# A change to a kernel

A Trainium2 kernel in raw Bass for eight cores. Each change is traced through the code before it is run; then its result is given, and at the end why.

## The inputs

From the reference program:

~~~python
kernel_name = 'mk_seq_postln_d1_jaxref_1024_e2bbf3'
def setup_inputs(seed: int = 0):
    np.random.seed(seed)
    _w = jnp.asarray
    def _L0_attn_setup():
        import jax, jax.numpy as jnp
        import numpy as np
        B, T, E, H = (1, 2048, 1024, 16)
        HD = E // H
        key = jax.random.key(seed)
        ks = jax.random.split(key, 8)
        s = 0.02
        mk = lambda k, sh: jax.random.normal(k, sh, jnp.float32) * s
        return {'x': jax.random.normal(ks[0], (B, T, E), jnp.float32), 'wq': mk(ks[1], (E, E)), 'bq': jnp.zeros((E,), jnp.float32), 'wk': mk(ks[2], (E, E)), 'bk': jnp.zeros((E,), jnp.float32), 'wv': mk(ks[3], (E, E)), 'bv': jnp.zeros((E,), jnp.float32), 'wg': mk(ks[4], (E, E)), 'bg': jnp.zeros((E,), jnp.float32), 'wo': mk(ks[5], (E, E)), 'bo': jnp.zeros((E,), jnp.float32), 'wd': mk(ks[6], (H, E)), 'bd': jnp.zeros((H,), jnp.float32), 'gamma': jnp.ones((E,), jnp.float32), 'beta': jnp.zeros((E,), jnp.float32)}
    _L0_attn_in = _L0_attn_setup()
    def _L0_ffn_setup():
        import jax, jax.numpy as jnp
        import numpy as np
        B, K, D = (128, 32, 1024)
        E = 32
        H = int(D * 0.25)
        def _rsqrt_uniform(key, shape, d):
            bound = d ** (-0.5)
            return jax.random.uniform(key, shape, jnp.float32, -bound, bound)
        key = jax.random.key(seed)
        ks = jax.random.split(key, 7)
        return {'x': jax.random.normal(ks[0], (B, K, D), jnp.float32), 'router_w': _rsqrt_uniform(ks[1], (E, D), D), 'router_b': _rsqrt_uniform(ks[2], (E,), D), 'weights1': _rsqrt_uniform(ks[3], (E, D, H), H), 'bias1': _rsqrt_uniform(ks[4], (E, H), H), 'weights2': _rsqrt_uniform(ks[5], (E, H, D), D), 'bias2': _rsqrt_uniform(ks[6], (E, D), D)}
    _L0_ffn_in = _L0_ffn_setup()
    _d = {
        "L0_attn_x": _L0_attn_in["x"],
        "L0_attn_wq": _L0_attn_in["wq"],
        "L0_attn_bq": _L0_attn_in["bq"],
        "L0_attn_wk": _L0_attn_in["wk"],
        "L0_attn_bk": _L0_attn_in["bk"],
        "L0_attn_wv": _L0_attn_in["wv"],
        "L0_attn_bv": _L0_attn_in["bv"],
        "L0_attn_wg": _L0_attn_in["wg"],
        "L0_attn_bg": _L0_attn_in["bg"],
        "L0_attn_wo": _L0_attn_in["wo"],
        "L0_attn_bo": _L0_attn_in["bo"],
        "L0_attn_wd": _L0_attn_in["wd"],
        "L0_attn_bd": _L0_attn_in["bd"],
        "L0_attn_gamma": _L0_attn_in["gamma"],
        "L0_attn_beta": _L0_attn_in["beta"],
        "L0_ffn_router_w": _L0_ffn_in["router_w"],
        "L0_ffn_router_b": _L0_ffn_in["router_b"],
        "L0_ffn_weights1": _L0_ffn_in["weights1"],
        "L0_ffn_bias1": _L0_ffn_in["bias1"],
        "L0_ffn_weights2": _L0_ffn_in["weights2"],
        "L0_ffn_bias2": _L0_ffn_in["bias2"],
    }
    _x0 = _d["L0_attn_x"]
    _d["L0_attn_x"] = jax.random.normal(jax.random.fold_in(jax.random.key(seed), 1), (8, 4096, 1024), dtype=_x0.dtype)
    del _x0
    return _d
~~~

## The kernel

This version passes the check below. Parts that the changes do not touch are left out, as marked.

~~~python
import math
import numpy as np
import concourse.bass as bass
import concourse.mybir as mybir
from concourse.bass_utils import run_bass_kernel_spmd
from concourse.bass import IndirectOffsetOnAxis
F32 = mybir.dt.float32
BF16 = mybir.dt.bfloat16
AF = mybir.ActivationFunctionType
ALU = mybir.AluOpType
AXX = mybir.AxisListType.X
D = 1024
H = 16
HD = 64
NE = 32
HF = 256
# ... lines 17 to 19 left out
SPE = 256
RP = 1028
# ... lines 22 to 179 left out
def host_constants(T):
    c = {}
    c["cIdent"] = np.eye(128, dtype=np.float32)
# ... lines 183 to 195 left out
    c["cJ"] = np.broadcast_to(np.arange(512, dtype=np.float32), (128, 512)).copy()
# ... lines 197 to 203 left out
    c["cEx"] = np.broadcast_to(ex, (128, 16)).copy()
# ... lines 205 to 212 left out
    c["cOnesB"] = np.ones((128, 128), dtype=np.float32)
    c["cRevE"] = np.broadcast_to(NE - np.arange(NE, dtype=np.float32), (128, NE)).copy()
    c["cIdF"] = np.eye(16, dtype=np.float32)
    c["cSc"] = np.broadcast_to(np.array([-5.0 * LN2C, 1e-5],
# ... lines 217 to 219 left out
CONST_SPECS = {
    "cIdent": (lambda T: [128, 128], BF16),
# ... lines 222 to 232 left out
    "cOnesB": (lambda T: [128, 128], BF16),
# ... lines 234 to 243 left out
    def take(self, shape, dt, align=None):
        n = int(np.prod(shape[1:]))
        if align:
            self.off = (self.off + align - 1) // align * align
        if dt in (F32, mybir.dt.int32, mybir.dt.uint32):
            if self.off % 2:
                self.off += 1
            n *= 2
        v = self.t[:shape[0], self.off:self.off + n]
        self.off += n
        assert self.off <= self.n, f"carve overflow {self.off} > {self.n}"
        if dt in (F32, mybir.dt.int32, mybir.dt.uint32):
            v = v.bitcast(dt)
        if len(shape) == 3:
            v = v.rearrange("p (a b) -> p a b", a=shape[1], b=shape[2])
        elif len(shape) == 4:
            v = v.rearrange("p (a b c) -> p a b c", a=shape[1], b=shape[2],
                            c=shape[3])
        return v
def build_program(T=4096, detect_races=True):
    nc = bass.Bass("TRN2", target_bir_lowering=False,
                   detect_race_conditions=detect_races)
    NTB = T // 512
    NQ4 = T // 1024
    NTC = T // 128
# ... lines 269 to 273 left out
    for b in ["bq", "bk", "bv", "bg", "bo", "gamma", "beta"]:
# ... lines 275 to 277 left out
    ap["rw"] = nc.dram_tensor("rw", [NE, D], F32, kind="ExternalInput").ap()
    ap["rb"] = nc.dram_tensor("rb", [NE], F32, kind="ExternalInput").ap()
    ap["w1"] = nc.dram_tensor("w1", [NE, D, HF], F32, kind="ExternalInput").ap()
    ap["b1"] = nc.dram_tensor("b1", [NE, HF], F32, kind="ExternalInput").ap()
    ap["w2"] = nc.dram_tensor("w2", [NE, HF, D], F32, kind="ExternalInput").ap()
    ap["b2"] = nc.dram_tensor("b2", [NE, D], F32, kind="ExternalInput").ap()
# ... lines 284 to 286 left out
    sc = {}
    sc["rw"] = nc.dram_tensor("rw_bf", [NE, D], BF16, kind="Internal").ap()
    sc["w1"] = nc.dram_tensor("w1_bf", [NE, D, HF], BF16, kind="Internal").ap()
    sc["w2"] = nc.dram_tensor("w2_bf", [NE, HF, D], BF16, kind="Internal").ap()
    sc["x"] = nc.dram_tensor("x_bf", [T, D], BF16, kind="Internal").ap()
    sc["b2"] = nc.dram_tensor("b2_bf", [NE, D], BF16, kind="Internal").ap()
    sc["gt"] = nc.dram_tensor("gt_sc", [D, T], BF16, kind="Internal").ap()
    sc["ot"] = nc.dram_tensor("ot_sc", [D, T], BF16, kind="Internal").ap()
    sc["xs"] = nc.dram_tensor("xs_sc", [NE * SPE + T, RP], BF16, kind="Internal").ap()
    from contextlib import ExitStack
    es = ExitStack()
    def sb(name, shape, dt):
        return es.enter_context(nc.sbuf_tensor(name, shape, dt))
    MEMN = 103936
    mem = sb("mem", [128, MEMN], BF16)
    cb = {}
    for name, (shfn, dt) in CONST_SPECS.items():
        if name in STREAMED_CONSTS:
            continue
        cb[name] = sb(name + "_s", shfn(T), dt)
# ... lines 307 to 313 stand in the diff
    gsum = sb("gsum", [128, 8, T // 512], F32)
    gsq = sb("gsq", [128, 8, T // 512], F32)
    gnsc = sb("gnsc", [128, 8], F32)
    gnbi = sb("gnbi", [128, 8], F32)
    smal = sb("smal", [128, 64], F32)
    NCONST = 16 * (len(cb) + 11)
    def sem(name):
        return es.enter_context(nc.semaphore(name))
    nc.const_aps.register(F32, -5.0 * LN2C, cb["cSc"][:, 0:1])
    nc.const_aps.register(F32, 1e-5, cb["cSc"][:, 1:2])
    NPR = H // 2
    plan = Plan(NPR, NTB)
    NT = plan.nt
    PER = NT // NPR
    TILES, ENTS, SEGS = plan.tiles, plan.entries, plan.segs
    esF = ExitStack()
    cv = Carver(mem, MEMN)
# ... lines 331 to 368 left out
    xsum = cv.take([128, 8, NTB], F32)
# ... lines 370 to 386 left out
    Sp = [esF.enter_context(nc.psum_tensor(f"S{i}", [128, 1024], F32)) for i in range(2)]
    od = esF.enter_context(nc.psum_tensor("od", [128, 1024], F32))
# ... lines 389 to 397 left out
    s_ffn = sem("ffn_staged")
# ... lines 399 to 447 left out
    UNITS = NPR * NTB
    XLAST = max(plan.turn[k] for k in plan.order if k[0] in ("K", "Q", "V", "G")) + 1
    U7 = UNITS - NTB
# ... lines 451 to 455 left out
    def norm_act(e, i):
        a, b = PARTS[i]
        e.wait_ge(s_gnv, i + 1)
        e.activation(out=gnl[:, a:b], in_=gnv[:, a:b], func=AF.Ln, bias=1e-5, scale=1.0
# ... lines 460 to 462 left out
    def gate(e, key):
# ... lines 464 to 467 left out
        e.activation(out=egt[:, :], in_=rg[k % 2][:, :], func=AF.Tanh,
                     bias=hbg[:, key[1]:key[1] + 1], scale=0.5).then_inc(s_ge, 1)
    with nc.Block("blkF") as blk:
        @blk.gpsimd
        def _(e):
# ... lines 473 to 480 left out
            def scale_v(p, tb):
# ... lines 482 to 484 left out
                e.tensor_tensor(vh[:, p % 2, 4 * tb:4 * tb + 4, :]
# ... lines 486 to 490 left out
                                .broadcast_to([128, 4, 2, 64]), ALU.mult).then_inc(s_vh, 1)
            def ffn(k):
                e_, cc = divmod(k, 10)
                if cc < 8:
                    e.dma_start(out=sc["w1"][e_, :, :].rearrange("(p c) f -> c p f", c=8)[cc],
                                in_=ap["w1"][e_, 128 * cc:128 * (cc + 1), :],
                                allow_slow_non_contiguous=True).then_inc(s_ffn, 16)
                else:
                    cc -= 8
                    e.dma_start(out=sc["w2"][e_, :, :].rearrange("(p c) f -> c p f", c=2)[cc],
                                in_=ap["w2"][e_, 128 * cc:128 * (cc + 1), :],
                                allow_slow_non_contiguous=True).then_inc(s_ffn, 16)
            NFF = 10 * NE
            NZ = (NE * SPE + T) // 128
            NX = T // 256
            e.memset(ztile[:, 0:1024], 0.0).then_inc(s_zt, 1)
            e.memset(ztile[:, 1024:1026].bitcast(mybir.dt.uint32), NOID).then_inc(s_zt, 1)
            e.memset(ztile[:, 1026:1028].bitcast(F32), -1.0).then_inc(s_zt, 1)
            e.dma_start(out=wdr[:, :], in_=ap["wd"][:, :]).then_inc(s_wd, 16)
            e.wait_ge(s_zt, 3)
            load_rows(0)
            load_rows(1)
            for tb in range(NTB):
                if tb >= 2:
                    e.wait_ge(s_xtr, 8 * (tb - 1))
                for ts_ in range(4):
                    r0 = 512 * tb + 128 * ts_
                    e.dma_start(out=xrow[:, tb % 2, ts_, :], in_=ap["x"][r0:r0 + 128, :]
                                ).then_inc(s_x[tb % 2], 16)
                if tb == 1:
# ... lines 521 to 528 stand in the diff
            load_rows(4)
            done, late = 0, len(plan.order) - EARLY - 120
            for i, key in enumerate(plan.order[EARLY:]):
                if key[0] in ("W", "O") and WNO[key] + 2 < len(WSEQ):
                    load_rows(WNO[key] + 2)
                elif key[0] == "V":
                    scale_v(key[1], key[2])
                while done < min(NFF + NZ + NX, (NFF + NZ + NX) * (i + 1) // late):
                    if done < NFF:
                        ffn(done)
                    elif done < NFF + NX:
                        r0 = 256 * (done - NFF)
                        e.dma_start(out=sc["x"][r0:r0 + 256, :], in_=ap["x"][r0:r0 + 256, :]
                                    ).then_inc(s_ffn, 16)
                    else:
                        z = done - NFF - NX
# ... lines 545 to 551 stand in the diff
            for name in cb:
                e.dma_start(out=cb[name][...], in_=ap[name][...]).then_inc(s_const, 16)
                nconst += 16
            for b in ["bq", "bk", "bv", "bg", "gamma", "beta"]:
                e.dma_start(out=pp[b][:, :], in_=ap[b].rearrange("(c p) -> p c", p=128),
                            allow_slow_non_contiguous=True).then_inc(s_const, 16)
                nconst += 16
            e.dma_start(out=bd_pp[:, :], in_=ap["bd"].rearrange("(p o) -> p o", o=1),
                        allow_slow_non_contiguous=True).then_inc(s_const, 16)
            for dst, name in ((cj5, "cJ"), (ckq, "cKQ"), (ckc, "cKC"), (cex, "cEx")):
                e.dma_start(out=dst[:, :], in_=ap[name][:, :]).then_inc(s_const, 16)
            nconst += 80
            assert nconst == NCONST
            e.dma_start(out=b1_pp[:, :, :], in_=ap["b1"].rearrange("e (h p) -> p e h", p=128),
                        allow_slow_non_contiguous=True).then_inc(s_b1, 16)
            def load_cs(g):
                if g >= 2:
                    e.wait_ge(s_kv, 2 * (g - 1))
                tb = g % NTB
# ... lines 571 to 574 left out
            def store_o(u):
                p, qt = divmod(u, NTB)
                e.wait_ge(s_on, u + 1)
                e.dma_start(out=sc["ot"][128 * p:128 * (p + 1), 512 * qt:512 * (qt + 1)],
# ... lines 579 to 581 left out
            for key in plan.order:
                if key[0] == "QR" and 8 * key[1] + key[2] + 2 < UNITS:
                    load_cs(8 * key[1] + key[2] + 2)
                elif key[0] == "G":
# ... lines 586 to 588 left out
                    e.dma_start(out=sc["gt"][128 * p:128 * (p + 1), 512 * tb:512 * (tb + 1)],
# ... lines 590 to 592 left out
                elif key == ("N", 0, 0):
# ... lines 594 to 598 left out
                    for j in range(NIT + 4):
# ... lines 600 to 602 left out
                        if j < NIT:
                            e.dma_start(out=ogb[:, j % 4, 0, :],
                                        in_=sc["ot"][128 * c:128 * (c + 1), q0:q0 + 1024]
                                        ).then_inc(s_ogl[j % 4], 16)
                        e.dma_start(out=ogb[:, j % 4, 1, :],
                                    in_=sc["gt"][128 * c:128 * (c + 1), q0:q0 + 1024]
# ... lines 609 to 613 left out
        def _(e):
# ... lines 615 to 617 left out
            def chunk(key, c):
# ... lines 619 to 623 left out
                if kind in ("W", "O"):
# ... lines 625 to 627 left out
                    for dc in range(4 * c, 4 * c + 4):
                        mm = e.transpose(rgb[k % 2][:, 128 * dc:128 * (dc + 1)],
                                         wrow[:, i % 2, 128 * dc:128 * (dc + 1)],
                                         cb["cIdent"][:, :])
                elif kind in ("K", "Q", "G"):
# ... lines 633 to 635 left out
                    mm = e.matmul(bank[:, :], wT[:, w, c, :], xT[:, c, 512 * tb:512 * (tb + 1)],
                                  start=(c == 0), stop=(c == 7))
                elif kind == "N":
                    a, b = PARTS[tb]
                    e.wait_ge(s_gns, tb + 1)
                    mm = e.matmul(bank[:, 0:2 * (b - a)], cb["cBlk"][:, :], gnr[:, :, a:b],
                                  start=True, stop=True)
                elif kind in ("KR", "QR"):
                    e.wait_ge(s_ring, plan.turn[kind[0], p, tb] + 1)
                    mm = e.matmul(bank[:, :], cb["cPerm"][:, :], qts[:, "KQ".index(kind[0]), :],
                                  start=True, stop=True)
                else:
# ... lines 648 to 650 left out
                    for dc in range(8):
                        mm = e.matmul(bank[:, 128 * c:128 * (c + 1)], xT[:, dc, t0:t0 + 128],
                                      wT[:, 2, dc, :], start=(dc == 0), stop=(dc == 7))
                if c == plan.chunks(key) - 1:
                    mm.then_inc(s_grp, 1)
# ... lines 656 to 660 left out
            def x_transposes(tb):
                e.wait_ge(s_x[tb % 2], 64 * (tb // 2 + 1))
                for dc in range(8):
# ... lines 664 to 666 left out
                    for ts_ in range(4):
                        mm = e.transpose(Spb[i % 4][:, 128 * ts_:128 * (ts_ + 1)],
                                         xrow[:, tb % 2, ts_, 128 * dc:128 * (dc + 1)],
                                         cb["cIdent"][:, :])
                    mm.then_inc(s_xtr, 1)
# ... lines 672 to 674 left out
            for tb in range(NTB):
                if tb + 1 < NTB:
# ... lines 677 to 682 left out
            for dc in range(8):
                mm = e.transpose(od[:, :].bitcast(BF16)[:, 16 * dc:16 * (dc + 1)],
                                 wdr[:, 128 * dc:128 * (dc + 1)], cb["cIdent"][0:16, 0:16])
            mm.then_inc(s_dp, 1)
            e.wait_ge(s_dv, 3)
            for dc in range(8):
                mm = e.matmul(od[0:16, 512:513], wdT[:, dc, :], xmb[:, dc:dc + 1],
                              start=(dc == 0), stop=(dc == 7))
            mm.then_inc(s_dp, 1)
            e.wait_ge(s_dv, 8)
            e.matmul(od[:, 0:16], on16[:, :], ldg[:, :], start=True, stop=True).then_inc(s_dp, 1)
            def entry_o(x):
# ... lines 695 to 698 left out
                mm = None
                for h in range(2):
                    mm = e.matmul(od[64 * h:64 * h + 64, c0:c1],
# ... lines 702 to 705 left out
                return mm
            def entry_d(x, quad, h, start, zero=False):
# ... lines 708 to 711 left out
                elif kind == 0:
                    st = cb["cOnesB"][:, 0:32]
                else:
                    st = wbf[:, 2 * p + h, kt:kt + 1].broadcast_to([128, 32])
# ... lines 716 to 724 left out
            for n in range(plan.nit):
                if n < NT:
# ... lines 727 to 731 left out
                    for h in range(2):
                        mm = e.matmul(Sp[n % 2][:, 512 * h:512 * (h + 1)],
# ... lines 734 to 736 left out
                    mm.then_inc(s_S, 1)
# ... lines 738 to 752 left out
                if plan.rows[n]:
# ... lines 754 to 757 left out
                    while x < x1:
                        if x + 1 < x1 and whole(x) and whole(x + 1):
                            for h in range(2):
                                entry_d(x, 0, h, x == s["first"])
                                mm = entry_d(x + 1, 1, h, not odd_open)
                            odd_open = True
                            x += 2
                        else:
                            for h in range(2):
                                mm = entry_d(x, 0, h, x == s["first"])
                            x += 1
                    if x1 - 1 == s["last"]:
                        if not odd_open:
                            for h in range(2):
                                mm = entry_d(s["first"], 1, h, True, zero=True)
                        mm.then_inc(s_seg, 1)
                if plan.sel_at[n]:
# ... lines 775 to 781 left out
                    e.matmul(rg[k % 2][:, :], cb["cSel"][:, :], dbf[:, :], start=True, stop=True
# ... lines 783 to 790 left out
        def _(e):
            for tb in range(NTB):
# ... lines 793 to 800 left out
            e.activation(out=dch[:, 4:5], in_=dch[:, 3:4], func=AF.Exp, bias=-5.0 * LN2C,
# ... lines 802 to 828 left out
        def _(e):
            def rope(p, tb, isq, dst):
# ... lines 831 to 844 left out
                e.tensor_tensor(dst[:, p % 2, 512 * tb:512 * (tb + 1)], rt1[:, :], rt2[:, :],
# ... lines 846 to 900 left out
            def read_segment(sg):
# ... lines 902 to 926 left out
                elif qt < 4:
# ... lines 928 to 934 left out
                    e.scalar_tensor_tensor(a2, a2, col, ejt[:, :].rearrange("p (o q) -> p o q", o=1)
                                           .broadcast_to([128, 2, 512]), ALU.mult, ALU.mult
# ... lines 937 to 955 left out
            def divide(u):
                p, qt = divmod(u, 8)
                e.wait_ge(s_rc, 4 * u + 4)
                if u >= U7:
                    dst = og[:, NPR - 1, 512 * qt:512 * (qt + 1)]
                    e.wait_ge(s_grp, XLAST)
                else:
                    dst = onb[:, u % 2, :]
# ... lines 964 to 966 left out
                e.scalar_tensor_tensor(dst, oacc[:, u % 2, 0:512], 1.0,
# ... lines 968 to 972 left out
                e.scalar_tensor_tensor(sqj[:, :], dst, 1.0, dst,
                                       ALU.mult, ALU.mult, accum_out=gsq[:, p, qt:qt + 1]
                                       ).then_inc(s_sqd, 1)
            def norm_sums(i):
                a, b = PARTS[i]
                bv = pp["bv"][:, a:b]
                e.wait_ge(s_sqd, NTB * b)
# ... lines 980 to 1005 left out
            def gated(j):
                c, q0 = j // 4, 1024 * (j % 4)
                dst = og[:, c, q0:q0 + 1024]
                own = j < NIT
                o = ogb[:, j % 4, 0, :] if own else dst
# ... lines 1011 to 1019 left out
                e.tensor_tensor(dst, o, ogb[:, j % 4, 1, :], ALU.mult).then_inc(s_ogm, 1)
# ... lines 1021 to 1031 left out
            e.wait_ge(s_xev, 8 * NTB)
# ... lines 1033 to 1045 left out
            e.tensor_scalar(ldg[:, :], cb["cIdF"][0:16, 0:16], dch[:, 6:7], None, ALU.mult
# ... lines 1047 to 1050 left out
            e.tensor_tensor(wcol[:, :, :],
                            ckc[:, :].rearrange("p (o k) -> p o k", o=1).broadcast_to([128, H, NKT]),
                            ldB[:, :].rearrange("p (h o) -> p h o", o=1).broadcast_to([128, H, NKT]),
# ... lines 1054 to 1061 left out
            e.tensor_tensor(ctab[:, :, :],
                            cex[:, :].rearrange("p (o k) -> p o k", o=1).broadcast_to([128, NPR, 16]),
                            ldp[:, :].rearrange("p (h o) -> p h o", o=1).broadcast_to([128, NPR, 16]),
# ... lines 1065 to 1098 left out
                    gated(OG_AT[n])
            norm_factors(1)
            for j in range(NIT, NIT + 4):
                gated(j)
    esF.close()
    esC = ExitStack()
    U32 = mybir.dt.uint32
    NXB = 4
    x0 = 8 * T + 4 * T
    x2v = mem[:, x0:x0 + NTC * RP].rearrange("p (t d) -> p t d", d=RP)
    cv = Carver(mem, MEMN)
    cv.off = x0 + NTC * RP
    xr = cv.take([128, 4, 1024], BF16)
    sln = cv.take([128, 3, 1024], F32)
# ... lines 1113 to 1120 stand in the diff
    lst = cv.take([128, 7, NTC], F32)
    mstat = cv.take([128, 16], F32)
    ssum = cv.take([128, 2, 2], F32)
    ssq = cv.take([128, 2, 2], F32)
    msk = cv.take([128, 32, NE], BF16)
    run = cv.take([128, 33, NE], BF16)
    rt_mx = cv.take([128, 8], F32)
    rt_eq = cv.take([128, 8, NE], F32)
    rt_val = cv.take([128, 8, NE], F32)
    rt_m = cv.take([128, 8], F32)
    rt_tmp = cv.take([128, 8, NE], F32)
    rt_r = cv.take([128, 8], F32)
    rt_e = cv.take([128, 8], F32)
    rt_ov = cv.take([128, 8], F32)
# ... lines 1135 to 1137 left out
    cvx = Carver(mem[:, x0:x0 + NTC * RP], NTC * RP)
# ... lines 1139 to 1144 left out
    WB = ([wsp[:, i, :, :] for i in (2, 3)]
          + [og[:, :, 512 * k:512 * (k + 1)] for k in range(NTB)]
          + [wsp[:, i, :, :] for i in (0, 1)])
    NWB = len(WB)
    def w1v(n):
        return WB[n % NWB][:, 0:4, :].rearrange("p c (o f) -> p c o f", o=2)
    def w2v(n):
        return WB[n % NWB][:, 4:8, :]
    pt = [esC.enter_context(nc.psum_tensor(f"pt{i}", [128, 1024], BF16)) for i in range(2)]
    ph = [esC.enter_context(nc.psum_tensor(f"ph{i}", [128, 512], F32)) for i in range(2)]
    pz = [esC.enter_context(nc.psum_tensor(f"pz{i}", [128, 1024], F32)) for i in range(2)]
    x2id = x2v[:, :, 1024:1026].bitcast(U32)
    x2ex = x2v[:, :, 1026:1028].bitcast(F32)
    BAT = [(0, 8), (8, 16), (16, 24), (24, 28), (28, 32)]
    RD0 = [1]
    for (t0, t1) in BAT:
# ... lines 1161 to 1167 stand in the diff
    s_lsq = sem("ln1_squared")
    s_lva = sem("ln1_variance_step")
    s_lsd = sem("ln1_deviation")
    s_lrs = sem("ln1_factors_step")
    s_x2 = sem("x2_normalised")
    s_tid = sem("token_ids_written")
    s_x2t = sem("x2T_transposed")
    s_x2e = sem("x2T_evacuated")
    s_lgt = sem("logits_done")
    s_rank = sem("ranks_done")
    s_rd = sem("router_step")
    s_cnt = sem("counts_pe")
# ... lines 1180 to 1186 stand in the diff
    s_w1 = sem("w1_done")
    s_h = sem("h_relu")
    s_w2 = sem("w2_done")
    s_s1 = sem("y_plus_x")
    s_idc = sem("ids_copied")
    s_sq = sem("ln2_squared")
    s_va = sem("ln2_variance_step")
    s_sd = sem("ln2_deviation")
    s_rs = sem("ln2_factors_step")
    s_nm = sem("ln2_normalised")
    s_os = [sem(f"out_scattered{i}") for i in range(4)]
    nmean = mstat[:, 0:4].rearrange("p (a b) -> p a b", a=2)
    nvar = mstat[:, 4:8].rearrange("p (a b) -> p a b", a=2)
    nstd = mstat[:, 8:12].rearrange("p (a b) -> p a b", a=2)
    nbia = mstat[:, 12:16].rearrange("p (a b) -> p a b", a=2)
    nrst = smal[:, 0:4].rearrange("p (a b) -> p a b", a=2)
    def load_w(e, n):
        q = n % NWB
        if n >= NWB:
            e.wait_ge(s_w1, 2 * (n - NWB) + 2)
        e.dma_start(out=w1v(n), in_=sc["w1"][n, :, :].rearrange("(p c o) f -> p c o f", c=4, o=2)
                    ).then_inc(s_w1l[q], 16)
        if n >= NWB:
            e.wait_ge(s_w2, 2 * (n - NWB) + 2)
        e.dma_start(out=w2v(n),
                    in_=sc["w2"][n, :, :].rearrange("(p k) (h f) -> p (k h) f", k=2, h=2)
                    ).then_inc(s_w2l[q], 16)
    def load_x(e, n):
        if n >= NXB:
            e.wait_ge(s_s1, 2 * (n - NXB) + 2)
            e.wait_ge(s_idc, n - NXB + 1)
        e.dma_start(out=xsr[:, n % NXB, :, :],
                    in_=sc["xs"][SPE * n:SPE * (n + 1), :].rearrange("(b p) d -> p b d", p=128)
                    ).then_inc(s_xsl[n % NXB], 16)
    with nc.Block("blkT") as blk:
        @blk.sync
        def _(e):
            for t in range(NTC):
                if t >= 4:
                    e.wait_ge(s_res, t - 3)
                e.dma_start(out=xr[:, t % 4, :], in_=sc["x"][128 * t:128 * (t + 1), :]
                            ).then_inc(s_xr[t % 4], 16)
                if t == 3:
                    load_w(e, 0)
# ... lines 1231 to 1244 stand in the diff
                if n + NWB < NE:
                    load_w(e, n + NWB)
            for i in range(4):
                e.wait_ge(s_xr[i], 16 * (NTC // 4))
            for i in range(4):
# ... lines 1250 to 1259 stand in the diff
                          ).then_inc(s_tid, 1)
            e.wait_ge(s_tid, 1)
            for b, (t0, t1) in enumerate(BAT):
                e.wait_ge(s_rd, RD0[b + 1])
                for t in range(t0, t1):
                    e.indirect_dma_start(sc["xs"][:, :],
                                         IndirectOffsetOnAxis(idxall[:, t:t + 1], 0),
                                         x2v[:, t, :], None).then_inc(s_scat, 16)
            for m in range(NE):
                for b in range(2):
                    k = 2 * m + b
                    e.wait_ge(s_nm, k + 1)
                    e.wait_ge(s_idc, m + 1)
                    e.indirect_dma_start(out[:, :],
                                         IndirectOffsetOnAxis(ids[:, 2 * (m % NXB) + b:2 * (m % NXB) + b + 1], 0),
                                         oout[:, k % 4, :], None, bounds_check=last_row,
                                         oob_is_err=False).then_inc(s_os[k % 4], 16)
            for i in range(4):
                e.wait_ge(s_os[i], 16 * (2 * NE // 4))
        @blk.tensor
        def _(e):
            def project(t):
                if t >= 2:
                    e.wait_ge(s_res, t - 1)
                for c in range(8):
                    for nh in range(2):
                        e.matmul(pz[t % 2][:, 512 * nh:512 * (nh + 1)],
# ... lines 1287 to 1296 stand in the diff
                if t >= 2:
                    e.wait_ge(s_x2e, t - 1)
                for dc in range(8):
                    mm = e.transpose(pt[t % 2][:, 128 * dc:128 * (dc + 1)],
                                     x2v[:, t, 128 * dc:128 * (dc + 1)], cb["cIdent"][:, :])
                mm.then_inc(s_x2t, 1)
            def logits(t):
                b = [t0 <= t < t1 for (t0, t1) in BAT].index(True)
                if t == 0:
                    e.wait_ge(s_rw, 128)
                if t == BAT[b][0] and b >= 2:
                    e.wait_ge(s_rd, RD0[b - 1])
                e.wait_ge(s_x2e, t + 1)
                i = t - BAT[b][0]
# ... lines 1311 to 1318 stand in the diff
                e.wait_ge(s_rd, RD0[b] + 5 + t1 - t0)
                e.matmul(dst, cb["cLTs"][:, :], msk[:, t0:t1, :], start=True, stop=False)
                e.matmul(dst, cb["cOnesB"][:, :], run[:, t0:t1, :], start=False, stop=True
                         ).then_inc(s_rank, 1)
            def xst_group(n, g):
                i = 2 * n + g
                if i >= 2:
                    e.wait_ge(s_xse, i - 1)
                for dc in range(8):
                    mm = e.transpose(pt[g][:, 128 * dc:128 * (dc + 1)],
                                     xsr[:, n % NXB, g, 128 * dc:128 * (dc + 1)],
                                     cb["cIdent"][:, :])
                mm.then_inc(s_xst, 1)
# ... lines 1332 to 1339 stand in the diff
                    for kc in range(2):
                        for nh in range(2):
                            e.matmul(pz[b][:, 512 * nh:512 * (nh + 1)],
                                     hts[:, m % 2, 256 * kc + 128 * b:256 * kc + 128 * (b + 1)],
                                     w2v(m)[:, 2 * kc + nh, :],
# ... lines 1345 to 1352 stand in the diff
                if s < NTC:
                    project(s)
                if 0 <= s - 3 < NTC:
                    x2_transposes(s - 3)
# ... lines 1357 to 1363 stand in the diff
            e.matmul(pz[0][:, 0:NE], cb["cOnesB"][:, :], run[:, 32, :],
                     start=True, stop=True).then_inc(s_cnt, 1)
            for n in range(NE):
                if n == 0:
                    e.wait_ge(s_xsl[0], 16)
                    xst_group(0, 0)
                    xst_group(0, 1)
                if n + 1 < NE:
                    e.wait_ge(s_xsl[(n + 1) % NXB], 16 * ((n + 1) // NXB + 1))
                    xst_group(n + 1, 0)
                    xst_group(n + 1, 1)
                e.wait_ge(s_xse, 2 * n + 2)
                e.wait_ge(s_w1l[n % NWB], 16 * (n // NWB + 1))
                if n >= 2:
                    e.wait_ge(s_h, 2 * (n - 1))
                for hh in range(2):
                    for dc in range(8):
                        mm = e.matmul(ph[n % 2][:, 256 * hh:256 * (hh + 1)],
                                      w1v(n)[:, dc // 2, dc % 2, 128 * hh:128 * (hh + 1)],
                                      xst[:, n % 2, dc, :], start=(dc == 0), stop=(dc == 7))
                    mm.then_inc(s_w1, 1)
# ... lines 1385 to 1390 left out
        def _(e):
            for dc in range(8):
                e.dma_start(out=rwt[:, dc, :], in_=sc["rw"][:, 128 * dc:128 * (dc + 1)],
# ... lines 1394 to 1400 left out
            def deviation1(t):
                e.wait_ge(s_lva, 2 * t + 2)
                e.activation(out=lst[:, 4, t:t + 1], in_=lst[:, 3, t:t + 1], func=AF.Sqrt,
                             bias=1e-5, scale=-1.0).then_inc(s_lsd, 1)
            def normalise1(t):
                e.wait_ge(s_lrs, 2 * t + 2)
                e.activation(out=x2v[:, t, 0:1024], in_=sln[:, t % 3, :], func=AF.Identity,
                             bias=lst[:, 6, t:t + 1], scale=lst[:, 5, t:t + 1]).then_inc(s_x2, 1)
            for s in range(NTC + 2):
                if s < NTC:
                    square1(s)
                if 0 <= s - 1 < NTC:
                    deviation1(s - 1)
                if 0 <= s - 2 < NTC:
# ... lines 1415 to 1425 left out
            def deviation(m):
# ... lines 1427 to 1429 left out
                e.activation(out=nstd[:, m % 2, :], in_=nvar[:, m % 2, :], func=AF.Sqrt,
                             bias=1e-5, scale=-1.0).then_inc(s_sd, 1)
            def normalise(m, b):
# ... lines 1433 to 1436 left out
                e.activation(out=oout[:, k % 4, :], in_=s1t[:, k % 4, :], func=AF.Identity,
                             bias=nbia[:, m % 2, b:b + 1], scale=nrst[:, m % 2, b:b + 1]
                             ).then_inc(s_nm, 1)
            for n in range(NE + 2):
                if n < NE:
# ... lines 1442 to 1444 left out
                    for hh in range(2):
                        e.activation(out=hts[:, n % 2, 256 * hh:256 * (hh + 1)],
                                     in_=ph[n % 2][:, 256 * hh:256 * (hh + 1)], func=AF.Relu,
                                     bias=b1_pp[:, n, hh:hh + 1], scale=1.0).then_inc(s_h, 1)
# ... lines 1449 to 1459 left out
        def _(e):
            def residual(t):
                e.wait_ge(s_op, t + 1)
                e.wait_ge(s_xr[t % 4], 16 * (t // 4 + 1))
                if t >= 3:
                    e.wait_ge(s_x2, t - 2)
                e.scalar_tensor_tensor(sln[:, t % 3, :], pz[t % 2][:, :], 1.0, xr[:, t % 4, :],
                                       ALU.mult, ALU.add, accum_out=lst[:, 0, t:t + 1]
                                       ).then_inc(s_res, 1)
# ... lines 1469 to 1483 left out
            def evac(t):
                e.wait_ge(s_x2t, t + 1)
                if t >= 2:
                    e.wait_ge(s_lgt, t - 1)
                e.tensor_copy(xt2[:, t % 2, :, :].rearrange("p a b -> p (a b)"), pt[t % 2][:, :]
                              ).then_inc(s_x2e, 1)
            def rev(n):
                return (cb["cRevE"][:, :].rearrange("p (o k) -> p o k", o=1)
                        .broadcast_to([128, n, NE]))
            def wide(v, n):
                return v.rearrange("p (t o) -> p t o", o=1).broadcast_to([128, n, NE])
            def masks(b):
                t0, t1 = BAT[b]
                n, r = t1 - t0, RD0[b]
                lg = ph[b % 2][:, 0:32 * n].rearrange("p (t k) -> p t k", k=NE)
                e.wait_ge(s_lgt, t1)
# ... lines 1500 to 1510 left out
                e.tensor_tensor(msk[:, t0:t1, :], rev(n), wide(rt_m[:, 0:n], n),
                                ALU.is_equal).then_inc(s_rd, 1)
                for t in range(t0, t1):
# ... lines 1514 to 1516 left out
            def slots(b):
                t0, t1 = BAT[b]
                n = t1 - t0
# ... lines 1520 to 1522 left out
                e.tensor_tensor(rt_tmp[:, 0:n, :], rk, msk[:, t0:t1, :], ALU.mult
# ... lines 1524 to 1529 left out
                e.tensor_copy(x2ex[:, t0:t1, :],
# ... lines 1531 to 1536 left out
                e.scalar_tensor_tensor(rt_df[:, 0:n], cb["cPCM"][:, t0:t1],
# ... lines 1538 to 1543 left out
                e.tensor_tensor(idxall[:, t0:t1], rt_sl[:, 0:n], rt_df[:, 0:n],
                                ALU.add).then_inc(s_rd, 1)
            def xevac(n):
                for g in range(2):
                    e.wait_ge(s_xst, 2 * n + g + 1)
                    if n >= 2 and g == 0:
                        e.wait_ge(s_w1, 2 * (n - 1))
                    e.tensor_copy(xst[:, n % 2, :, 128 * g:128 * (g + 1)],
                                  pt[g][:, :].rearrange("p (a b) -> p a b", a=8)
                                  ).then_inc(s_xse, 1)
            def summed(m, b):
                k = 2 * m + b
                e.wait_ge(s_w2, k + 1)
                if k >= 4:
                    e.wait_ge(s_nm, k - 3)
                e.scalar_tensor_tensor(s1t[:, k % 4, :], pz[b][:, :], 0.0,
                                       xsr[:, m % NXB, b, 0:1024], ALU.max, ALU.add,
# ... lines 1561 to 1578 stand in the diff
            e.wait_ge(s_rd, RD0[-1] + 1)
            e.tensor_copy(cnt_i[:, :], rt_c[:, :]).then_inc(s_rd, 1)
            xevac(0)
            for n in range(NE + 2):
                if n + 1 < NE:
                    xevac(n + 1)
                if n >= 2:
                    m = n - 2
                    e.wait_ge(s_sq, 2 * m + 2)
                    e.wait_ge(s_va, 3 * m + 2)
                    e.tensor_tensor(nvar[:, m % 2, :], nvar[:, m % 2, :], ssq[:, m % 2, :],
                                    ALU.subtract).then_inc(s_va, 1)
                if 1 <= n <= NE:
                    m = n - 1
# ... lines 1593 to 1647 left out
    with nc.Block("blkG") as blk:
        @blk.sync
        def _(e):
            over = e.value_load(cnt_i[0:1, 0:1])
            with e.If(over > SPE):
                e.sem_inc(g_free, 1)
                e.sem_inc(g_wf, 1)
                with e.Fori(0, T // 128) as i:
                    e.wait_ge(g_free, 1)
                    e.sem_inc(g_free, -1)
                    e.dma_start(out=xg, in_=sc["xs"][bass.ds(i * 128 + NE * SPE, 128), :]
                                ).then_inc(g_ld, 16)
                    with e.Fori(0, NE) as n:
                        e.wait_ge(g_wf, 1)
                        e.sem_inc(g_wf, -1)
                        e.dma_start(out=w1v(0),
                                    in_=sc["w1"][bass.ds(n, 1), :, :].rearrange(
                                        "o (p c z) f -> p (o c) z f", c=4, z=2)).then_inc(g_lw, 16)
# ... lines 1666 to 1672 stand in the diff
                                    ).then_inc(g_lw, 16)
        @blk.tensor
        def _(e):
            over = e.value_load(cnt_i[0:1, 0:1])
            with e.If(over > SPE):
                with e.Fori(0, T // 128) as i:
                    e.wait_ge(g_ld, 16)
                    e.sem_inc(g_ld, -16)
                    for dc in range(8):
                        mm = e.transpose(pt[0][:, 128 * dc:128 * (dc + 1)],
                                         xg[:, 128 * dc:128 * (dc + 1)], cb["cIdent"][:, :])
                    mm.then_inc(g_t, 1)
                    e.wait_ge(g_te, 1)
                    e.sem_inc(g_te, -1)
                    with e.Fori(0, NE) as n:
                        e.wait_ge(g_lw, 64)
                        e.sem_inc(g_lw, -64)
                        for hh in range(2):
                            for dc in range(8):
                                mm = e.matmul(ph[0][:, 128 * hh:128 * (hh + 1)],
                                              w1v(0)[:, dc // 2, dc % 2, 128 * hh:128 * (hh + 1)],
                                              xgT[:, dc, :], start=(dc == 0), stop=(dc == 7))
                        mm.then_inc(g_w1, 1)
                        e.wait_ge(g_h, 2)
                        e.sem_inc(g_h, -2)
                        for nh in range(2):
                            for kc in range(2):
                                e.matmul(pz[0][:, 512 * nh:512 * (nh + 1)],
                                         hg[:, 128 * kc:128 * (kc + 1)],
                                         w2v(0)[:, 2 * kc + nh, :],
# ... lines 1703 to 1709 stand in the diff
        def _(e):
            over = e.value_load(cnt_i[0:1, 0:1])
            with e.If(over > SPE):
                with e.Fori(0, T // 128) as i:
                    with e.Fori(0, NE) as n:
                        e.wait_ge(g_w1, 1)
                        e.sem_inc(g_w1, -1)
                        for hh in range(2):
                            e.activation(out=hg[:, 128 * hh:128 * (hh + 1)],
                                         in_=ph[0][:, 128 * hh:128 * (hh + 1)], func=AF.Relu,
                                         bias=gb1[:, hh:hh + 1], scale=1.0).then_inc(g_h, 1)
                    e.wait_ge(g_s1, 1)
                    e.sem_inc(g_s1, -1)
                    e.activation(out=junk[:, :], in_=gacc, func=AF.Square,
# ... lines 1724 to 1726 left out
                    e.activation(out=nstd[:, 0, 0:1], in_=nvar[:, 0, 0:1], func=AF.Sqrt,
                                 bias=1e-5, scale=-1.0).then_inc(g_sd, 1)
                    e.wait_ge(g_rs, 1)
                    e.sem_inc(g_rs, -1)
                    e.activation(out=oout[:, 0, :], in_=gacc, func=AF.Identity,
                                 bias=nbia[:, 0, 0:1], scale=nrst[:, 0, 0:1]).then_inc(g_nm, 1)
        @blk.vector
        def _(e):
# ... lines 1735 to 1738 left out
            with e.If(over > SPE):
                with e.Fori(0, T // 128) as i:
# ... lines 1741 to 1748 left out
                    with e.Fori(0, NE) as n:
# ... lines 1750 to 1756 left out
                        e.tensor_scalar(gtmp, pz[0][:, :], 0.0, gm, ALU.max, ALU.mult
# ... lines 1758 to 1801 left out
def make_in_maps(inputs, T=4096):
# ... lines 1803 to 1806 left out
    base = {
# ... lines 1808 to 1811 left out
        "wo": inputs["L0_attn_wo"], "bo": inputs["L0_attn_bo"],
        "wd": inputs["L0_attn_wd"], "bd": inputs["L0_attn_bd"],
        "gamma": inputs["L0_attn_gamma"], "beta": inputs["L0_attn_beta"],
        "rw": inputs["L0_ffn_router_w"], "rb": inputs["L0_ffn_router_b"],
        "w1": inputs["L0_ffn_weights1"], "b1": inputs["L0_ffn_bias1"],
        "w2": inputs["L0_ffn_weights2"], "b2": inputs["L0_ffn_bias2"],
# ... lines 1818 to 1834 left out
~~~

## The check

Each version is built for the chip and then run in the instruction-level simulator with its race detector on. The run must end, and the outputs must be finite and agree with the reference within bounds. A version can fail by a data race, a semaphore race, a deadlock, NaN or inf, wrong values, a read of memory that it has not written, or a refusal by the build. The simulator fills memory that was never written with NaN and refuses most reads of bytes that still belong to an earlier tile. The race detector takes semaphore waits and drains, with what follows from them, as order. Queue order serves between TensorE's matmuls and transposes, except in the row-tile case below; on another engine it does not order a compute instruction's write after an earlier compute instruction's read, whatever the distance. It also counts as data races, when nothing orders them, two engines on one PSUM bank and 32-partition quadrant, reads included; two matmuls from different row tiles of one tiling mode into one bank and quadrant; and two Pool instructions in which different Q7 cores both read or both write the same 16 partitions, the cores being counted from each operand's start partition. A wait on an engine's compute instruction covers its earlier compute instructions. Most reads of SBUF or PSUM bytes last written under another tensor's name are refused, padding included.

## Change 1, to the kernel above

~~~diff
--- before.py
+++ after.py
@@ -307,7 +307,6 @@
     pp = {}
     for b in ["bq", "bk", "bv", "bg", "gamma", "beta"]:
         pp[b] = sb(b + "_pp", [128, 8], F32)
-    rb_row = sb("rb_row", [1, NE], BF16)
     bd_pp = sb("bd_pp", [16, 1], F32)
     b1_pp = sb("b1_pp", [128, NE, 2], F32)
     ldB = sb("ldB", [128, 16], F32)
@@ -521,8 +520,6 @@
                     load_rows(2)
             e.dma_start(out=sc["rw"][:, :], in_=ap["rw"][:, :]).then_inc(s_ffn, 16)
             e.dma_start(out=sc["b2"][:, :], in_=ap["b2"][:, :]).then_inc(s_ffn, 16)
-            e.dma_start(out=rb_row[0:1, :], in_=ap["rb"].rearrange("(o d) -> o d", o=1)
-                        ).then_inc(s_ffn, 16)
             for tb in range(NTB):
                 scale_v(0, tb)
             load_rows(3)
@@ -545,7 +542,7 @@
                         e.dma_start(out=sc["xs"][128 * z:128 * (z + 1), :], in_=ztile[:, :]
                                     ).then_inc(s_ffn, 16)
                     done += 1
-            e.wait_ge(s_ffn, 16 * (3 + NFF + NX + NZ))
+            e.wait_ge(s_ffn, 16 * (2 + NFF + NX + NZ))
         @blk.sync
         def _(e):
             nconst = 0
@@ -1113,8 +1110,8 @@
     junk = cv.take([128, 1024], BF16)
     xt2 = cv.take([128, 2, 8, 128], BF16)
     rwt = cv.take([128, 8, NE], BF16)
-    b2all = cv.take([NE, 1024], BF16)
-    bo_row = cv.take([1, 1024], BF16)
+    bias = cv.take([128, 1024], BF16)
+    b2g = cv.take([1, 1024], BF16)
     idxall = cv.take([128, 32], U32)
     ids = cv.take([128, 2 * NXB], U32)
     cnt_i = cv.take([128, 1], mybir.dt.int32)
@@ -1161,7 +1158,8 @@
         RD0.append(RD0[-1] + 5 + (t1 - t0) + 9)
     RD_END = RD0[-1] + 2
     s_rw = sem("rwT_landed")
-    s_bo = sem("bo_landed")
+    s_bz = sem("bias_zeroed")
+    s_bo = sem("biases_landed")
     s_xr = [sem(f"xres_landed{i}") for i in range(4)]
     s_op = sem("outproj_done")
     s_res = sem("residual_added")
@@ -1180,7 +1178,6 @@
     s_scat = sem("xs_scattered")
     s_w1l = [sem(f"w1_landed{i}") for i in range(NWB)]
     s_w2l = [sem(f"w2_landed{i}") for i in range(NWB)]
-    s_b2l = sem("b2_landed")
     s_xsl = [sem(f"xs_landed{i}") for i in range(NXB)]
     s_xst = sem("xsT_transposed")
     s_xse = sem("xsT_evacuated")
@@ -1231,14 +1228,11 @@
                     load_w(e, 1)
                 if t % 4 == 3 and t >= 7:
                     load_w(e, 2 + (t - 7) // 4)
-            for k in range(NTB - 1, NTB):
-                e.wait_ge(s_op, 4 * k + 4)
-                load_w(e, 2 + k)
-            load_w(e, NTB + 2)
-            load_w(e, NTB + 3)
             e.wait_ge(s_scat, 16 * NTC)
             for n in range(3):
                 load_x(e, n)
+            for n in range(NTB + 1, NWB):
+                load_w(e, n)
             for n in range(NE):
                 if n + 3 < NE:
                     load_x(e, n + 3)
@@ -1250,10 +1244,13 @@
                 e.wait_ge(s_os[i], 16 * (2 * NE // 4))
         @blk.gpsimd
         def _(e):
-            e.dma_start(out=bo_row[0:1, :], in_=ap["bo"].rearrange("(o d) -> o d", o=1)
+            e.memset(bias[:, :], 0.0).then_inc(s_bz, 1)
+            e.wait_ge(s_bz, 1)
+            e.dma_start(out=bias[NE:NE + 1, :], in_=ap["bo"].rearrange("(o d) -> o d", o=1)
                         ).then_inc(s_bo, 16)
-            e.dma_start(out=b2all[0:16, :], in_=ap["b2"][0:16, :]).then_inc(s_b2l, 16)
-            e.dma_start(out=b2all[16:32, :], in_=ap["b2"][16:32, :]).then_inc(s_b2l, 16)
+            e.dma_start(out=bias[NE + 1:NE + 2, 0:NE], in_=ap["rb"].rearrange("(o d) -> o d", o=1)
+                        ).then_inc(s_bo, 16)
+            e.dma_start(out=bias[0:NE, :], in_=ap["b2"][:, :]).then_inc(s_bo, 16)
             last_row = e.alloc_register("last_row")
             e.reg_mov(last_row, T - 1)
             e.tensor_copy(x2id, cb["cPCM"][:, :].rearrange("p (t o) -> p t o", o=1)
@@ -1287,10 +1284,11 @@
                                  og[:, c, 128 * t:128 * (t + 1)],
                                  wot[:, c, 512 * nh:512 * (nh + 1)], start=(c == 0), stop=False)
                 if t == 0:
-                    e.wait_ge(s_bo, 16)
+                    e.wait_ge(s_bo, 48)
                 for nh in range(2):
-                    mm = e.matmul(pz[t % 2][:, 512 * nh:512 * (nh + 1)], cb["cOnesB"][0:1, :],
-                                  bo_row[0:1, 512 * nh:512 * (nh + 1)], start=False, stop=True)
+                    mm = e.matmul(pz[t % 2][:, 512 * nh:512 * (nh + 1)],
+                                  cb["cIdent"][:, NE:NE + 1].broadcast_to([128, 128]),
+                                  bias[:, 512 * nh:512 * (nh + 1)], start=False, stop=True)
                 mm.then_inc(s_op, 1)
             def x2_transposes(t):
                 e.wait_ge(s_x2, t + 1)
@@ -1311,8 +1309,8 @@
                 dst = ph[b % 2][:, 32 * i:32 * (i + 1)]
                 for dc in range(8):
                     e.matmul(dst, xt2[:, t % 2, dc, :], rwt[:, dc, :], start=(dc == 0), stop=False)
-                e.matmul(dst, cb["cOnesB"][0:1, :], rb_row[0:1, :],
-                         start=False, stop=True).then_inc(s_lgt, 1)
+                e.matmul(dst, cb["cIdent"][:, NE + 1:NE + 2].broadcast_to([128, 128]),
+                         bias[:, 0:NE], start=False, stop=True).then_inc(s_lgt, 1)
             def ranks(b):
                 t0, t1 = BAT[b]
                 dst = ph[b % 2][:, 256:256 + 32 * (t1 - t0)]
@@ -1332,8 +1330,6 @@
             def second(m):
                 e.wait_ge(s_h, 2 * m + 2)
                 e.wait_ge(s_w2l[m % NWB], 16 * (m // NWB + 1))
-                if m == 0:
-                    e.wait_ge(s_b2l, 32)
                 for b in range(2):
                     if m >= 1:
                         e.wait_ge(s_s1, 2 * (m - 1) + b + 1)
@@ -1345,8 +1341,8 @@
                                      start=(kc == 0), stop=False)
                     for nh in range(2):
                         mm = e.matmul(pz[b][:, 512 * nh:512 * (nh + 1)],
-                                      cb["cIdent"][0:NE, m:m + 1].broadcast_to([NE, 128]),
-                                      b2all[:, 512 * nh:512 * (nh + 1)],
+                                      cb["cIdent"][:, m:m + 1].broadcast_to([128, 128]),
+                                      bias[:, 512 * nh:512 * (nh + 1)],
                                       start=False, stop=True)
                     mm.then_inc(s_w2, 1)
             for s in range(NTC + 6):
@@ -1357,7 +1353,7 @@
                 if 0 <= s - 4 < NTC:
                     logits(s - 4)
                 for b, (t0, t1) in enumerate(BAT):
-                    if s == t1 + 4:
+                    if s == t1 + 5:
                         ranks(b)
             e.wait_ge(s_rd, RD0[-1])
             e.wait_ge(s_res, NTC)
@@ -1561,18 +1557,18 @@
                                        accum_out=ssum[:, m % 2, b:b + 1]).then_inc(s_s1, 1)
             e.memset(run[:, 0, :], 0.0).then_inc(s_rd, 1)
             for s in range(NTC + 7):
-                if s < NTC:
-                    residual(s)
+                if 0 <= s - 4 < NTC:
+                    evac(s - 4)
                 if 0 <= s - 1 < NTC:
                     variance1(s - 1)
                 if 0 <= s - 2 < NTC:
                     factors1(s - 2)
-                if 0 <= s - 4 < NTC:
-                    evac(s - 4)
+                if s < NTC:
+                    residual(s)
                 for b, (t0, t1) in enumerate(BAT):
                     if s == t1 + 4:
                         masks(b)
-                    if s == t1 + 5:
+                    if s == t1 + 6:
                         slots(b)
             e.wait_ge(s_cnt, 1)
             e.tensor_reduce(rt_c[:, :], pz[0][:, 0:NE], AXX, ALU.max).then_inc(s_rd, 1)
@@ -1666,7 +1662,7 @@
                         e.dma_start(out=w2v(0),
                                     in_=sc["w2"][bass.ds(n, 1), :, :].rearrange(
                                         "o (p k) (h f) -> p (o k h) f", k=2, h=2)).then_inc(g_lw, 16)
-                        e.dma_start(out=bo_row[0:1, :], in_=sc["b2"][bass.ds(n, 1), :]
+                        e.dma_start(out=b2g[0:1, :], in_=sc["b2"][bass.ds(n, 1), :]
                                     ).then_inc(g_lw, 16)
                         e.dma_start(out=gb1, in_=ap["b1"][bass.ds(n, 1), :].rearrange(
                             "o (h p) -> p (o h)", p=128), allow_slow_non_contiguous=True
@@ -1703,7 +1699,7 @@
                                          start=(kc == 0), stop=False)
                             mm = e.matmul(pz[0][:, 512 * nh:512 * (nh + 1)],
                                           cb["cOnesB"][0:1, :],
-                                          bo_row[0:1, 512 * nh:512 * (nh + 1)],
+                                          b2g[0:1, 512 * nh:512 * (nh + 1)],
                                           start=False, stop=True)
                         mm.then_inc(g_w2, 1)
         @blk.scalar
~~~

### Trace

1. The hunks in order.
   - `rb_row` is removed.
   - Its load in blkF is removed.
   - The final `s_ffn` constant goes from 3 to 2.
   - `b2all` and `bo_row` become `bias` [128,1024] and `b2g` [1,1024].
   - Semaphore `s_bz` is added.
   - `s_b2l` is removed.
   - The sync queue drops its `s_op` waits and moves `load_w(9..11)` behind `s_scat` and `load_x(0..2)`.
   - Pool memsets `bias`, then issues three DMAs on `s_bo`.
   - The bias matmuls in `project`, `logits` and `second` become K=128.
   - `ranks` moves to `t1 + 5`.
   - Vector runs `evac` first and `residual` last, with `slots` at `t1 + 6`.
   - blkG uses `b2g`.

2. `s_ffn` count: the rw and b2 copies give two increments of 16, plus NFF, NX and NZ. The removed DMA carried the third, so 16*(2+...) is the exact total. The other `s_ffn` DMAs printed are unchanged. NCONST counts the sync queue's loads only, which did not include rb.

3. Space: `take` uses only `shape[1:]`, so [32,1024]+[1,1024] and [128,1024]+[1,1024] both consume 2048 bf16 columns. `idxall` and the tensors after it stay at the same offsets.

4. Who writes `bias` before PE reads it? The memset covers 128 rows × 1024 columns, so no NaN remains. The wait `s_bz >= 1` orders the DMAs after it. The DMAs land in row 32, row 33 columns 0..31, and rows 0..31, which are disjoint. They are fp32 to bf16 casts issued from Pool, which the Trainium skill, "DMA: Bandwidth & Descriptors", ties to SWDGE. PE waits for 48, the full total of three increments of 16, so partial counts cannot pass. Earlier use of the bytes lies before the end of blkF, and they belong to the same tensor `mem`.

5. Values. In `project`, the stationary operand is column 32 of the identity, broadcast with step 0 to 128 columns, so out[m,f] = bias[32,f] = bo. In `logits`, column 33 picks row 33, columns 0..31 = rb. In `second(m)`, column m for m = 0..31 picks b2[m]. The other 127 rows contribute zero times finite values. Operands are bf16 in SBUF, both start at partition 0 with K=128, and the output is 512 columns in one bank or 32 columns in `ph`. start and stop are unchanged. Is the lost `s_b2l` wait needed? PE already passed `s_bo >= 48` at `project(0)`, well before `second(0)`.

6. Does that new wait block the start? Pool's memset is its first instruction and depends on nothing, so 48 arrives.

7. Weight loads: NWB = 12. Slots 2..9 are `og` blocks 0..7, and 10, 11 are `wsp` 0, 1. In the t loop, t=3 loads 0 and 1, t=7 loads 2, and t=31 loads 8. At t=31 the wait `s_res >= 28` covers tiles 24..27, which are block 6, the target of load 8. Load 9 overwrites block 7, read by projects 28..31. The removed wait was `s_op >= 32`. Is it replaced? `s_scat >= 512` needs the last scatters, which wait `s_rd >= RD0[5]`. That increment follows `masks(4)` with `s_lgt >= 32`, and `logits(31)` comes after `project(31)` on PE. The chain also covers whatever `project` read for slots 10 and 11. Next, `load_w(12)` at n=0 waits `s_w1 >= 2`, which needs only slot 0 and xs block 0, both already issued. `load_x(4)` at n=1 waits on m=0 work, also fed. Slots 9..11 are issued before the loop, so no cycle appears.

8. Vector order at a middle step, s=20. `evac(16)` waits `s_x2t >= 17`, from PE step 19. That transpose needs `normalise1(16)` at ACT step 18, which needs `factors1(16)` at vector step 18. `square1(18)`, earlier in that ACT step, needs `residual(18)`, also vector step 18. `variance1(19)` needs `square1(19)`, from `residual(19)` at step 19. `factors1(18)` needs `deviation1(18)` at ACT step 19, fed by `variance1(18)` at vector step 19. `residual(20)` needs `project(20)`, which waits `s_res >= 19`. Before that project, PE step 19 needs `evac(15)` from vector step 19. Every dependency goes to an earlier step.

9. First trips: `evac(0)` runs at s=4, when transposes of tile 0 are issued at PE step 3. `residual(3)` wants `s_x2 >= 1`, from `normalise1(0)` at ACT step 2, fed by `factors1(0)` at vector step 2. This closes.

10. Do the `s_rd` counts survive the new slot positions? Masks run at steps 12, 20, 28, 32, 36 and slots at 14, 22, 30, 34, 38. The sequence remains masks, slots, masks, slots, so the RD0 formula holds. The last slots step, 38, lies in range(39). The last ranks step, 37, lies in PE's range(38).

11. Ranks deadlock test: for b=0, PE step 13 waits for masks(0) at vector step 12. Before it, `logits(9)` needs `evac(9)` at vector step 13. Vector reaches that after step 12, and step 13 needs transposes from PE step 12 and project(13), which precedes ranks on PE. Then slots(0) at vector step 14 follows `residual(14)`, needing PE step 14, which comes after ranks. In the short batches, `logits(28)` at PE step 32 waits RD0[3], given by slots(2) at vector step 30. That waits for ranks(2) at PE step 29. All go backwards. The tail at vector step 36 onwards needs no further projects.

12. PSUM banks: could ranks or the next logits meet a Vector read? Ranks(b) writes `ph[b%2]` only after masks(b) finished reading. Logits of b+1 use the other bank. Logits of b+2 wait for RD0[b+1], after slots(b). `pt[t%2]` is rewritten only after `s_x2e >= t-1`, and `pz[t%2]` only after `s_res >= t-1`. The Trainium skill, "PSUM — Partial Sum Buffer", has a start clear a whole bank's bits. The logits groups in the bank are complete by the time ranks starts there.

13. Same-engine write hazards under the new Vector order: `xt2[t%2]` is rewritten behind `s_lgt >= t-1`, and `sln[t%3]` behind `s_x2 >= t-2`. `lst` columns are indexed by t, with `variance1` coming after ACT's square. The interior lines of `variance1` and `factors1` are left out, but their neighbours touch different buffers or other columns of `lst`. Router scratch is touched by masks and slots only, whose order is unchanged.

14. blkG: `b2g` row 0 is written under `g_lw`, and PE waits for 64 from four DMAs before reading it. The replacement keeps the same column count and source.

15. Forecast: no fault follows from the printed lines. The riskiest access is `load_w(9)` over `og` block 7 without its `s_op` wait, closed by `e.wait_ge(s_scat, 16 * NTC)` through `s_rd` and `s_lgt`. The residual doubt is in left-out helper bodies. The version should pass.

Verdict before the run: it passes the check (chance of passing: 89 in 100).

### Result

The version passed the check. It also gave the right result on a Trainium2 chip.

## Why change 1 passed

A near version failed with a data race:

~~~text
RaceCondition: Single-core race (core 0)
READ(mem) without proper synchronization with prior op WRITE(mem) that updates b2_landed to 16, but this READ only waited on b2_landed >= 0. The prior op is SDMA packets on SWDGE queue 0 (qPoolDynamic) engines 0,1,2,3,4,5,6,7,8,9,10,11,12,13,14,15 (#509 on engine 0).
Prior Instruction I-31187 :  PL DMACopy out=[dt.bfloat16@mem_set+95616:[[103936, 32], [1, 1024]]] in=[dt.float32@b2_set:[[1024, 32], [1, 1024]]] queue=qPoolDynamic mode=Copy oob_is_err=True cce_op=AluOpType.bypass single_packet=False ant_dge_precooked=False  update:S[b2_landed]+=16
[cut]
~~~

From that version to this one:

~~~diff
--- before.py
+++ after.py
@@ -1160,5 +1160,5 @@
     s_rw = sem("rwT_landed")
     s_bz = sem("bias_zeroed")
-    s_bo = sem("bo_landed")
+    s_bo = sem("biases_landed")
     s_xr = [sem(f"xres_landed{i}") for i in range(4)]
     s_op = sem("outproj_done")
@@ -1179,5 +1179,4 @@
     s_w1l = [sem(f"w1_landed{i}") for i in range(NWB)]
     s_w2l = [sem(f"w2_landed{i}") for i in range(NWB)]
-    s_b2l = sem("b2_landed")
     s_xsl = [sem(f"xs_landed{i}") for i in range(NXB)]
     s_xst = sem("xsT_transposed")
@@ -1252,5 +1251,5 @@
             e.dma_start(out=bias[NE + 1:NE + 2, 0:NE], in_=ap["rb"].rearrange("(o d) -> o d", o=1)
                         ).then_inc(s_bo, 16)
-            e.dma_start(out=bias[0:NE, :], in_=ap["b2"][:, :]).then_inc(s_b2l, 16)
+            e.dma_start(out=bias[0:NE, :], in_=ap["b2"][:, :]).then_inc(s_bo, 16)
             last_row = e.alloc_register("last_row")
             e.reg_mov(last_row, T - 1)
@@ -1286,5 +1285,5 @@
                                  wot[:, c, 512 * nh:512 * (nh + 1)], start=(c == 0), stop=False)
                 if t == 0:
-                    e.wait_ge(s_bo, 32)
+                    e.wait_ge(s_bo, 48)
                 for nh in range(2):
                     mm = e.matmul(pz[t % 2][:, 512 * nh:512 * (nh + 1)],
@@ -1332,6 +1331,4 @@
                 e.wait_ge(s_h, 2 * m + 2)
                 e.wait_ge(s_w2l[m % NWB], 16 * (m // NWB + 1))
-                if m == 0:
-                    e.wait_ge(s_b2l, 16)
                 for b in range(2):
                     if m >= 1:
~~~

The new bias matmuls contract over all 128 partitions. `project` needs only row `NE` of `bias`, yet it reads `bias[:, 512 * nh:512 * (nh + 1)]`, so rows 0 to 31 are read too, with zero weights. All three DMAs into `bias` must therefore land before `project(0)`. `e.wait_ge(s_bo, 48)` waits for the full 3 × 16. PE then keeps that order for `logits` and `second`, so no later wait is needed. The memset fills the remaining rows and finishes before the DMAs, through `e.wait_ge(s_bz, 1)`.

The near version put the b2 DMA on `s_b2l`, waited for only 32 on `s_bo` in `project(0)`, and waited for `s_b2l` only in `second(0)`. Its message names the b2 DMA I-31187 as the write and says the read waited on `b2_landed >= 0`. The reader is not named; likely it is the bias matmul of `project(0)`. Zero weights do not exempt a read. The rule is the check's: semaphore waits and what follows from them give the order. The DMA skill page agrees that only the full count means that the data has landed.

The trace in hindsight. The forecast was right. Step 4 decided it: three increments, 48, before the first PE read, which also replaces the `s_b2l` wait. Step 8 has one false sentence, "Every dependency goes to an earlier step": `residual(20)` at vector step 20 needs `project(20)` at PE step 20, the same number; it still closes, since that project waits for `s_res >= 19` and the PE steps before it need nothing later than vector step 19. Step 7 is wrong that `s_w1 >= 2` needs only slot 0 and xs block 0: at n=0 PE first waits for `s_xsl[1]` and transposes xs block 1, and `load_w(12)` also waits for `s_w2 >= 2`. Blocks 0 to 2 and weights 0 to 11 are issued before that loop, so these waits are fed too. Step 15 names `load_w(9)` as riskiest, while the near version broke at the `bias` wait; the chain it gives for `load_w(9)` does hold. Step 13 rests partly on left-out bodies of `variance1` and `factors1`, step 7 on the unprinted layout behind slots 10 and 11. The passing run settles these for the simulator, and the separate chip run gave the right result.

To carry over. When small operands are merged into one tile that matmuls read over all its partitions, check that the first such matmul waits for every DMA into the tile, including rows that its weights multiply by zero.
